# A change to a kernel

A Trainium2 kernel in raw Bass. Each change is traced through the code before it is run; then its result is given, and at the end why.

## The inputs

From the reference program:

~~~python
kernel_name = 'mk_metaformer_d4_conv_nchw256_r4_7f0809'
~~~

The reference program's inputs, by name, type and shape:

~~~text
x: float32 [8, 64, 32, 32]
L0_conv_w_qkv: float32 [768, 64]
L0_conv_w_out: float32 [64, 256]
L0_conv_b_out: float32 [64]
L0_ffn_Wg: float32 [64, 8]
L0_ffn_bg: float32 [8]
L0_ffn_W1: float32 [8, 64, 256]
L0_ffn_b1: float32 [8, 256]
L0_ffn_W2: float32 [8, 256, 64]
L0_ffn_b2: float32 [8, 64]
L1_conv_W: float32 [64, 64]
L1_conv_b: float32 [64]
L1_ffn_gate_w: float32 [64, 8]
L1_ffn_gate_b: float32 [8]
L1_ffn_W1: float32 [8, 64, 128]
L1_ffn_b1: float32 [8, 128]
L1_ffn_W2: float32 [8, 128, 64]
L1_ffn_b2: float32 [8, 64]
L2_conv_ln_w: float32 [64]
L2_conv_ln_b: float32 [64]
L2_conv_skip_scale: float32 [1]
L2_conv_proj_w: float32 [64, 64]
L2_conv_proj_b: float32 [64]
L2_conv_W_in: float32 [8, 66]
L2_conv_conv_w: float32 [48, 1, 3]
L2_conv_conv_b: float32 [48]
L2_conv_dt_bias: float32 [2]
L2_conv_A_log: float32 [2]
L2_conv_D: float32 [2]
L2_conv_rms_w: float32 [16]
L2_conv_W_out: float32 [16, 8]
L2_ffn_Wg: float32 [64, 8]
L2_ffn_bg: float32 [8]
L2_ffn_W1: float32 [8, 64, 256]
L2_ffn_b1: float32 [8, 256]
L2_ffn_W2: float32 [8, 256, 64]
L2_ffn_b2: float32 [8, 64]
L3_conv_w_reduce: float32 [64, 64]
L3_conv_w_span: float32 [9, 64]
L3_conv_gamma: float32 [64]
L3_conv_beta: float32 [64]
L3_ffn_Wr: float32 [64, 8]
L3_ffn_br: float32 [8]
L3_ffn_ln_g: float32 [8, 64]
L3_ffn_ln_b: float32 [8, 64]
L3_ffn_W1: float32 [8, 64, 256]
L3_ffn_b1: float32 [8, 256]
L3_ffn_W2: float32 [8, 256, 64]
L3_ffn_b2: float32 [8, 64]
~~~

## The kernel

This version passes the check below. Parts that the changes do not touch are left out, as marked.

~~~python
from contextlib import ExitStack
import numpy as np
import concourse.bass as bass
from concourse import mybir
FP32 = mybir.dt.float32
BF16 = mybir.dt.bfloat16
ALU = mybir.AluOpType
ACT = mybir.ActivationFunctionType
AX = mybir.AxisListType
B, C, S = 8, 64, 1024
R = 2
P = R * C
Q = B // R
T = 512
NT = Q * S // T
E = 8
TOK = 128
NG = Q * S // TOK
JS = S // TOK
PARTS = 3
GW = PARTS * R * E
SPLIT, DM, DIN, DST, NH, HD = 8, 8, 16, 16, 2, 8
TAPS = 3
# ... lines 24 to 29 stand in the diff
    sizes = [("ident", P), ("center", P), ("mean64", P), ("ones64", P), ("mean16", P),
             ("pairs", P), ("heads", P), ("rank", E), ("eps5", 1), ("eps6", 1), ("ones", P),
             ("l0_wkT", 256), ("l0_wvT", 256), ("l0_wq", 128), ("l0_woT", 128), ("l0_bo", 1),
             ("l1_wT", C), ("l1_b", C)]
# ... lines 34 to 40 stand in the diff
              ("l3_g", E), ("l3_b", E)]
    at, out = 0, {}
    for name, n in sizes:
# ... lines 44 to 49 left out
        self.sem, self.base = sem, 0
    def at(self, n):
        return n + self.base
class Chain:
    def __init__(self, eng, count, start=0):
        self.eng, self.count, self.start, self.n = eng, count, start, 0
    def step(self, ins):
        self.n += 1
        ins.then_inc(self.count.sem, 1)
        self.eng.wait_ge(self.count.sem, self.count.at(self.start + self.n))
def build(nc, x_dram, w_dram, sel_dram, out_dram, stages):
    ctx = ExitStack()
    with ctx:
# ... lines 63 to 65 left out
        def count(name):
            counts.append(Count(ctx.enter_context(nc.semaphore(name))))
            return counts[-1]
        X = sb("X", [P, Q * S])
        XN = sb("XN", [P, Q * S])
# ... lines 71 to 75 left out
        scratch = [nc.dram_tensor(f"scratch_{k}", (B, P, S), FP32, kind="Internal").ap() for k in "zxbc"]
        ys_dram = nc.dram_tensor("scratch_y", (B, P, S), FP32, kind="Internal").ap()
        PS = ctx.enter_context(nc.psum_tensor("PS", [P, 8, T], FP32))
        def w(name, lo=0, hi=None, rows=slice(None)):
            at, n = COLS[name]
            return W[rows, at + lo:at + (n if hi is None else hi)]
        def apart(eng):
            eng.wait_ge(loaded.sem, CREDIT + 64)
        def half(r):
            return slice(r * C, (r + 1) * C)
        class Arena:
            def __init__(self):
                self.used = 0
            def take(self, *shape):
                n = int(np.prod(shape))
                ap = ARENA[:, self.used:self.used + n]
                self.used += n
                assert self.used <= 23600, self.used
                if len(shape) == 2:
                    ap = ap.rearrange("p (a b) -> p a b", b=shape[1])
                if len(shape) == 3:
                    ap = ap.rearrange("p (a b c) -> p a b c", b=shape[1], c=shape[2])
                return ap
# ... lines 99 to 123 left out
        a_b1 = count("a_b1")
        a_b1copy = count("a_b1copy")
        a_ctx = count("a_ctx")
# ... lines 127 to 149 stand in the diff
        b_reduced = count("b_reduced")
        b_total = count("b_total")
        c_bc = count("c_bc")
# ... lines 153 to 169 left out
        m_cleared = count("m_cleared")
        m_dt = count("m_dt")
        m_input = count("m_input")
        m_proj = count("m_proj")
        m_rate = count("m_rate")
        m_silu = count("m_silu")
# ... lines 176 to 181 stand in the diff
        o_mean = count("o_mean")
        o_normed = count("o_normed")
        o_out = count("o_out")
# ... lines 185 to 202 left out
        with nc.Block() as block:
            @block.sync
            def _(sp):
                xv = x_dram.rearrange("(q r) c s -> (r c) q s", r=R)
                for r in range(R):
                    src = x_dram.rearrange("(q r) c s -> r c q s", r=R)[r]
                    sp.dma_start(X[half(r), :].rearrange("c (q s) -> c q s", q=Q), src).then_inc(loaded.sem, 16)
# ... lines 210 to 213 left out
            def _(pool):
                for c in counts:
                    pool.sem_inc(c.sem, CREDIT)
# ... lines 217 to 219 left out
        with nc.Block() as block:
            @block.vector
            def _(dve):
                nc.vector.tensor_copy(IDB[:, :], w("ident")).then_inc(stored.sem, 1)
                dve.wait_ge(stored.sem, stored.at(1))
        def tile(buf, t):
            return buf[:, bass.ds(t * T, T)]
        def layer_norm(dst, src, eps, affine=None):
            a = Arena()
            SQ, LOG, INV, NRM = a.take(2, T), a.take(2, T), a.take(2, T), a.take(2, T)
            with nc.Block() as block:
                @block.tensor
                def _(pe):
                    with pe.Fori(0, NT // 2) as i:
# ... lines 234 to 237 left out
                        for k in range(2):
                            pe.wait_ge(ln_squared.sem, ln_squared.at(i * 2 + (k + 1)))
                            nc.tensor.matmul(PS[:, 2 + k, :], w("mean64"), SQ[:, k, :],
# ... lines 241 to 246 stand in the diff
                            nc.scalar.activation(SQ[:, k, :], PS[:, k, :], ACT.Square)\
                                .then_inc(ln_squared.sem, 1)
                        for k in range(2):
                            act.wait_ge(ln_varied.sem, ln_varied.at(i * 2 + (k + 1)))
                            nc.scalar.activation(LOG[:, k, :], PS[:, 2 + k, :], ACT.Ln, bias=w(eps))\
# ... lines 252 to 257 left out
                def _(dve):
                    with dve.Fori(0, NT // 2) as i:
                        for k in range(2):
                            dve.wait_ge(ln_inverted.sem, ln_inverted.at(i * 2 + (k + 1)))
                            if affine is None:
                                nc.vector.tensor_tensor(tile(dst, i * 2 + k), PS[:, k, :], INV[:, k, :],
                                                        ALU.mult).then_inc(ln_normed.sem, 1)
                            else:
                                nc.vector.tensor_tensor(NRM[:, k, :], PS[:, k, :], INV[:, k, :],
                                                        ALU.mult).then_inc(ln_scaled.sem, 1)
# ... lines 268 to 276 left out
        def gate(layer, over_all):
# ... lines 278 to 281 left out
            PT = a.take(NG, GW // 2).rearrange("p a b -> p (a b)").bitcast(BF16)\
# ... lines 283 to 288 left out
            with nc.Block() as block:
                @block.tensor
                def _(pe):
# ... lines 292 to 297 left out
                    for t in range(NT):
                        if t >= 2:
                            pe.wait_ge(g_rows.sem, g_rows.at(t - 1))
                        bank = PS[0:GW, 2 + t % 2, 0:T // 2].bitcast(BF16)
                        for j in range(T // TOK):
                            last = nc.tensor.transpose(bank[:, j * TOK:(j + 1) * TOK],
                                                       PTW[:, t * (T // TOK) + j, :], IDB[:, :])
# ... lines 305 to 310 stand in the diff
                    nc.scalar.activation(D, D, ACT.Exp).then_inc(g_exp.sem, 1)
                    act.wait_ge(g_cleared.sem, g_cleared.at(1))
                    for t in range(NT):
                        act.wait_ge(g_turned.sem, g_turned.at(t + 1))
                        nc.scalar.copy(WT[0:GW, t * T:(t + 1) * T],
                                       PS[0:GW, 2 + t % 2, 0:T // 2].bitcast(BF16)).then_inc(g_rows.sem, 1)
                @block.gpsimd
                def _(pool):
                    nc.gpsimd.memset(ROWS[:, 0:2 * S], 0.0).then_inc(g_cleared.sem, 1)
# ... lines 320 to 364 left out
        def experts(layer):
# ... lines 366 to 368 left out
            XS, H = a.take(2, T), a.take(2, R * T)
            WB, TMP, SUM = a.take(2, T), a.take(2, T), a.take(2, T)
            with nc.Block() as block:
                @block.sync
                def _(sp):
                    with sp.Fori(0, NT // 2) as i:
                        for k in range(2):
                            sp.wait_ge(e_hidden.sem, e_hidden.at((i * 2 + k) * NB))
                            sp.dma_start(XS[:, k, :], tile(XN, i * 2 + k)).then_inc(e_input.sem, 16)
# ... lines 378 to 410 left out
                def _(act):
                    with act.Fori(0, NT // 2) as i:
                        for k in range(2):
                            t = i * 2 + k
                            for b in range(NB):
                                act.wait_ge(e_hidden.sem, e_hidden.at(t * NB + (b + 1)))
                                nc.scalar.activation(
                                    H[:, b % 2, :], PS[:, (b % 2) * R:(b % 2) * R + R, :].rearrange("p a b -> p (a b)"),
                                    ACT.Gelu, bias=w(layer + "_b1", b, b + 1)).then_inc(e_gelu.sem, 1)
                @block.vector
                def _(dve):
                    with dve.Fori(0, NT // 2) as i:
                        for k in range(2):
                            t = i * 2 + k
                            for e in range(E):
# ... lines 426 to 431 left out
                                nc.vector.scalar_tensor_tensor(
                                    TMP[:, e % 2, :] if e else SUM[:, k, :], PS[:, 4 + e % 2, :],
                                    w(layer + "_b2", e, e + 1), WB[:, e % 2, :],
                                    ALU.add, ALU.mult).then_inc(e_scaled.sem, 1)
# ... lines 436 to 452 left out
            for c in (e_weight, e_wcopy, e_out, e_scaled):
                c.base += NT * E
            e_added.base += NT * (E - 1)
# ... lines 456 to 464 stand in the diff
                    with sp.Fori(0, Q) as q:
                        sp.wait_ge(a_out.sem, a_out.at(q * 2))
                        sp.dma_start(XS, XN[:, bass.ds(q * S, S)]).then_inc(a_input.sem, 16)
                @block.tensor
# ... lines 469 to 531 stand in the diff
                                          start=True, stop=True)
# ... lines 533 to 580 stand in the diff
                            v.scalar_tensor_tensor(xt, PS[:, 4 + h, :], w("l0_bo"), xt, ALU.add, ALU.add)\
                                .then_inc(a_done.sem, 1)
        def similarity():
            a = Arena()
            XS, SQ, RN, XH = a.take(S), a.take(S), a.take(S), a.take(S)
            TT, RL, R2 = a.take(R, JS, C), a.take(R, S), a.take(R, S)
            with nc.Block() as block:
                @block.sync
                def _(sp):
                    with sp.Fori(0, Q) as q:
                        sp.wait_ge(s_mixed.sem, s_mixed.at(q * (JS * R)))
                        sp.dma_start(XS, XN[:, bass.ds(q * S, S)]).then_inc(s_input.sem, 16)
                @block.tensor
                def _(pe):
                    mm = nc.tensor.matmul
                    with pe.Fori(0, Q) as q:
# ... lines 597 to 608 left out
                        def similar(m):
                            for r in range(R):
                                pe.wait_ge(s_relu.sem, s_relu.at(q * (JS * R) + max(m * R + r - 1, 0)))
# ... lines 612 to 615 left out
                        def mix(m):
                            if m == 0:
                                pe.wait_ge(s_tcopy.sem, s_tcopy.at((q + 1) * R))
                            for r in range(R):
                                pe.wait_ge(s_power.sem, s_power.at(q * (JS * R) + (m * R + r + 1)))
# ... lines 621 to 625 left out
                        for m in range(1, JS):
                            similar(m)
                            mix(m - 1)
# ... lines 629 to 634 stand in the diff
                        step = Chain(act, s_root, q * 2).step
                        act.wait_ge(s_chain.sem, s_chain.at(q + 1))
                        step(nc.scalar.activation(SQ, RN, ACT.Ln))
                        step(nc.scalar.activation(SQ, SQ, ACT.Exp, scale=-0.5))
                        for m in range(JS):
                            for r in range(R):
                                act.wait_ge(s_sim.sem, s_sim.at(q * (JS * R) + (m * R + r + 1)))
                                act.wait_ge(s_power.sem, s_power.at(q * (JS * R) + max(m * R + r - 1, 0)))
# ... lines 643 to 646 left out
                def _(dve):
                    v = nc.vector
                    with dve.Fori(0, Q) as q:
# ... lines 650 to 658 left out
                        v.tensor_tensor(XH, XS, SQ, ALU.mult).then_inc(s_unit.sem, 1)
                        for m in range(JS):
                            for r in range(R):
                                dve.wait_ge(s_relu.sem, s_relu.at(q * (JS * R) + (m * R + r + 1)))
                                if m:
                                    dve.wait_ge(s_mixed.sem, s_mixed.at(q * (JS * R) + (m * R + r - 1)))
                                v.tensor_tensor(R2[:, r, :], RL[:, r, :], RL[:, r, :], ALU.mult)\
                                    .then_inc(s_power.sem, 1)
                        dve.wait_ge(s_mixed.sem, s_mixed.at((q + 1) * (JS * R)))
                        for h in range(2):
                            xt = X[:, bass.ds(q * S + h * T, T)]
                            v.tensor_tensor(xt, PS[:, 6 + h, :], xt, ALU.add).then_inc(s_done.sem, 1)
# ... lines 671 to 698 stand in the diff
                    for q in range(Q):
                        for h in range(2):
# ... lines 701 to 729 stand in the diff
                    step(f(EXPA, ABS, ACT.Exp, scale=-1.0))
                    step(f(LN1, EXPA, ACT.Ln, bias=1.0))
# ... lines 732 to 755 stand in the diff
                                         ALU.add, ALU.max))
# ... lines 757 to 762 stand in the diff
            XP, U, ST, Z, YS, LAST = (a.take(2, TM), a.take(3, TM), a.take(3, TM), a.take(2, TM),
                                      a.take(2, TM), a.take(2, DST))
            DXP = a.take(2, TM)
            DT, DEC, CARRY = ROWS[:, 0:S], ROWS[:, S:2 * S], ROWS[:, 2 * S:2 * S + P]
            x_rows = scratch[1].rearrange("b (g p) s -> (b g) p s", p=HD)
            y_rows = ys_dram.rearrange("b (g p) s -> (b g) p s", p=HD)
            for th in range(S // TM):
                now = slice(th * TM, (th + 1) * TM)
                with nc.Block() as block:
# ... lines 772 to 806 left out
                    def _(dve):
                        v = nc.vector
                        dve.wait_ge(c_bc.sem, c_bc.at(4 * 16))
                        with dve.Fori(0, HD // 2) as i:
                            for k in range(2):
# ... lines 812 to 816 left out
                                def scan(n):
# ... lines 818 to 825 left out
                                    v.tensor_tensor_scan(ST[:, j % 3, :], DEC[:, now], U[:, j % 3, :], first,
                                                         ALU.mult, ALU.add).then_inc(c_scan.sem, 1)
# ... lines 828 to 838 left out
                                if th == 0:
                                    dve.wait_ge(c_kept.sem, c_kept.at((p + 1) * DST))
                                    v.tensor_scalar(CARRY[:, bass.ds(p * DST, DST)], LAST[:, k, :], 1.0, None,
                                                    ALU.mult).then_inc(c_carry.sem, 1)
# ... lines 843 to 852 left out
                                    nc.tensor.matmul(PS[:, k, :], w("ident"), Z[:, j % 2, :], start=n == 0,
                                                     stop=n == DST - 1).then_inc(c_sum.sem, 1)
                    @block.scalar
                    def _(act):
                        with act.Fori(0, HD // 2) as i:
                            for k in range(2):
# ... lines 859 to 867 left out
                                nc.scalar.copy(YS[:, k, :], PS[:, k, :]).then_inc(c_ycopy.sem, 1)
# ... lines 869 to 878 left out
        def mamba_gate():
            a = Arena()
            YL, XL, ZL, G, SQ, ROOT, YN = (a.take(R, S) for _ in range(7))
            WO = a.take(C)
            with nc.Block() as block:
# ... lines 884 to 892 left out
                def _(pe):
                    mm = nc.tensor.matmul
                    with pe.Fori(0, Q) as q:
# ... lines 896 to 903 left out
                        for r in range(R):
                            n = q * R + r
                            pe.wait_ge(o_normed.sem, o_normed.at(n + 1))
                            for h in range(2):
                                last = mm(PS[half(r), 4 + h, :], WO, YN[:, r, h * T:(h + 1) * T],
                                          start=True, stop=True)
# ... lines 910 to 915 stand in the diff
                            act.wait_ge(o_gated.sem, o_gated.at(n + 1))
                            nc.scalar.activation(SQ[:, r, :], G[:, r, :], ACT.Square).then_inc(o_squared.sem, 1)
                            act.wait_ge(o_mean.sem, o_mean.at(n + 1))
                            step = Chain(act, o_root, n * 2).step
# ... lines 920 to 924 left out
                def _(dve):
                    v = nc.vector
                    v.tensor_scalar(WO, w("m_wout"), w("m_rms"), None, ALU.mult).then_inc(o_done.sem, 1)
                    with dve.Fori(0, Q) as q:
                        for r in range(R):
# ... lines 930 to 934 left out
                            v.tensor_tensor(G[:, r, :], G[:, r, :], ZL[:, r, :], ALU.mult).then_inc(o_gated.sem, 1)
# ... lines 936 to 945 left out
        def mamba_output():
            with nc.Block() as block:
# ... lines 948 to 953 left out
                            nc.tensor.matmul(PS[:, k, :], w("m_proj"), tile(XN, t), start=True, stop=True)\
                                .then_inc(p_out.sem, 1)
                @block.vector
                def _(dve):
                    with dve.Fori(0, NT // 2) as i:
                        for k in range(2):
                            t = i * 2 + k
                            dve.wait_ge(p_out.sem, p_out.at(t + 1))
                            nc.vector.scalar_tensor_tensor(tile(X, t), PS[:, k, :], w("m_projb"), tile(X, t),
                                                           ALU.add, ALU.add).then_inc(p_done.sem, 1)
        def involution():
            a = Arena()
            RR, RN = a.take(Q * S), a.take(Q * S)
            XP = a.take(PAD, PAD)
            TMP, SUM = a.take(2, T), a.take(2, T)
            TOTAL, NEGM, SS, SD, SCALE, SHIFT = (a.take(1) for _ in range(6))
            ROWS_T = T // IMG
            with nc.Block() as block:
                @block.tensor
                def _(pe):
                    mm = nc.tensor.matmul
# ... lines 975 to 977 left out
                    for src, done in ((TOTAL, 1), (SS, 2)):
                        pe.wait_ge(b_total.sem, b_total.at(done))
                        mm(PS[:, 0, 0:1], w("pairs"), src, start=True, stop=True).then_inc(b_moment.sem, 1)
                @block.scalar
                def _(act):
# ... lines 983 to 987 left out
                    f(RN, RR, ACT.Square, bias=NEGM, accum_out=SS).then_inc(b_total.sem, 1)
                    act.wait_ge(b_moment.sem, b_moment.at(2))
                    f(SD, PS[:, 0, 0:1], ACT.Sqrt, bias=w("eps5")).then_inc(b_total.sem, 1)
# ... lines 991 to 1054 left out
        def fold_gains():
            a = Arena()
            SHIFTED = a.take(E * 2)
            with nc.Block() as block:
# ... lines 1059 to 1065 left out
                def _(dve):
# ... lines 1067 to 1069 left out
                    for e in range(E):
                        v.tensor_scalar(w("L3_w1", e * 256, (e + 1) * 256), w("L3_w1", e * 256, (e + 1) * 256),
                                        w("l3_g", e, e + 1), None, ALU.mult).then_inc(f_done.sem, 1)
# ... lines 1073 to 1096 left out
def packed(inputs):
# ... lines 1098 to 1100 left out
    def put(name, a, rows=slice(None)):
        at, n = COLS[name]
        W[rows, at:at + n] = a.reshape(a.shape[0], n)
    p = _np.arange(P)
    eye = _np.eye(P, dtype=_np.float32)
    same = (p[:, None] // C == p[None, :] // C).astype(_np.float32)
# ... lines 1107 to 1133 left out
    for name, blocks in HIDDEN.items():
# ... lines 1135 to 1138 left out
        put(name + "_b1", g["b1"].reshape(E * blocks, 128).T)
        put(name + "_w2", g["W2"].reshape(E * blocks, 128, C).transpose(1, 0, 2))
        put(name + "_b2", both(g["b2"].T))
    m = {k[8:]: v for k, v in f.items() if k.startswith("L2_conv_")}
    put("m_lnw", both(m["ln_w"][:, None]))
# ... lines 1144 to 1151 stand in the diff
        for r in range(R):
            for s in range(SPLIT):
                wdt[r, s, :, q, q * R + r, s] = m["W_in"][:, 4 * DIN:]
    put("m_wdt", wdt.reshape(P, Q * P))
    put("m_dtb", _np.tile(m["dt_bias"][:, None], (P // NH, 1)))
# ... lines 1157 to 1196 left out
~~~

## The check

Each version is built for the chip and then run in the instruction-level simulator with its race detector on. The run must end, and the outputs must be finite and agree with the reference within bounds. A version can fail by a data race, a semaphore race, a deadlock, NaN or inf, wrong values, a read of memory that it has not written, or a refusal by the build. The simulator fills memory that was never written with NaN and refuses most reads of bytes that still belong to an earlier tile.

## Change 1, to the kernel above

~~~diff
--- before.py
+++ after.py
@@ -24,6 +24,7 @@
 WIN3 = 9
 IMG = 32
 PAD = IMG + 2
+LN_EXP = "natural_log_exp_and_others"
 CREDIT = 2
 HIDDEN = {"L0": 2, "L1": 1, "L2": 2, "L3": 2}
 def columns():
@@ -34,7 +35,7 @@
     for name, blocks in HIDDEN.items():
         sizes += [(name + "_wg", R * E), (name + "_bg", E), (name + "_w1", E * blocks * 128),
                   (name + "_w2", E * blocks * C), (name + "_b1", E * blocks), (name + "_b2", E)]
-    sizes += [("m_lnw", 1), ("m_lnb", 1), ("m_win", 4 * P), ("m_cw", TAPS * 3 * DIN),
+    sizes += [("m_lnw", 1), ("m_lnb", 1), ("m_win", 4 * P), ("m_cw", TAPS * 3),
               ("m_cb", 3), ("m_wdt", Q * P), ("m_dtb", 1), ("m_alog", 1), ("m_d", 1),
               ("m_rms", 1), ("m_wout", C), ("m_skip", 1), ("m_proj", P), ("m_projb", 1),
               ("i_wr", P), ("i_ws", WIN3 * P), ("i_gamma", 1), ("i_beta", 1),
@@ -127,23 +128,19 @@
         a_ctxcopy = count("a_ctxcopy")
         a_done = count("a_done")
         a_exp = count("a_exp")
-        a_gn = count("a_gn")
-        a_gnt = count("a_gnt")
-        a_gntcopy = count("a_gntcopy")
         a_input = count("a_input")
         a_inv = count("a_inv")
         a_k = count("a_k")
-        a_kt = count("a_kt")
         a_maxed = count("a_maxed")
         a_mt = count("a_mt")
         a_mtcopy = count("a_mtcopy")
-        a_ones = count("a_ones")
         a_out = count("a_out")
-        a_row = count("a_row")
-        a_rowcopy = count("a_rowcopy")
         a_sums = count("a_sums")
         a_turned = count("a_turned")
         a_xt = count("a_xt")
+        a_xturned = count("a_xturned")
+        a_pt = count("a_pt")
+        a_gt = count("a_gt")
         b_chain = count("b_chain")
         b_cleared = count("b_cleared")
         b_moment = count("b_moment")
@@ -176,6 +173,8 @@
         m_soft = count("m_soft")
         m_stored = [count(f"m_stored{k}") for k in range(2)]
         m_taps = count("m_taps")
+        m_raw = count("m_raw")
+        m_conv = count("m_conv")
         o_done = count("o_done")
         o_gated = count("o_gated")
         o_input = [count(f"o_input{k}") for k in range(2)]
@@ -241,6 +240,7 @@
                                              start=True, stop=True).then_inc(ln_varied.sem, 1)
                 @block.scalar
                 def _(act):
+                    act.preload_act_table_set(LN_EXP)
                     with act.Fori(0, NT // 2) as i:
                         for k in range(2):
                             act.wait_ge(ln_centered.sem, ln_centered.at(i * 2 + (k + 1)))
@@ -305,6 +305,7 @@
                         last.then_inc(g_turned.sem, 1)
                 @block.scalar
                 def _(act):
+                    act.preload_act_table_set(LN_EXP)
                     act.wait_ge(g_exp.sem, g_exp.at(1))
                     if over_all:
                         nc.scalar.activation(EX, EX, ACT.Exp).then_inc(g_exp.sem, 1)
@@ -456,9 +457,12 @@
             e_fold.base += NT
         def linear_attention():
             a = Arena()
-            XS, PT, XT = a.take(S), a.take(JS, 256), a.take(JS, R, C + 1)
-            NM, ROW, RS, GN, GNT = a.take(2), a.take(256), a.take(2), a.take(2, C), a.take(256)
-            CT, B1S, MT = a.take(2, P), a.take(2, C), a.take(C)
+            XS, PC, PT, XT = a.take(S), a.take(2, S), a.take(R, JS, 2 * P), a.take(JS, R, C)
+            NM, SUM, GT, CT = a.take(2 * R), a.take(2 * R), a.take(2 * P), a.take(2 * R, P)
+            B1S, MT = a.take(2 * R, C), a.take(C)
+            NU = 2 * R
+            def wide(bank, n=2):
+                return PS[:, bank:bank + n, :].rearrange("p a b -> p (a b)")
             with nc.Block() as block:
                 @block.sync
                 def _(sp):
@@ -469,63 +473,61 @@
                 def _(pe):
                     mm = nc.tensor.matmul
                     with pe.Fori(0, Q) as q:
+                        def k_of(u):
+                            r, b = divmod(u, 2)
+                            pe.wait_ge(a_exp.sem, a_exp.at(q * NU + max(u - 1, 0)))
+                            for h in range(2):
+                                last = mm(PS[:, 2 * (u % 2) + h, :], w("l0_wkT", b * P, (b + 1) * P, half(r)),
+                                          XS[half(r), h * T:(h + 1) * T], start=True, stop=True)
+                            last.then_inc(a_k.sem, 1)
+                        def turn(u):
+                            pe.wait_ge(a_exp.sem, a_exp.at(q * NU + (u + 1)))
+                            pe.wait_ge(a_pt.sem, a_pt.at(q * NU + u))
+                            for j in range(JS):
+                                last = nc.tensor.transpose(PS[:, 4 + j // 4, (j % 4) * TOK:(j % 4 + 1) * TOK],
+                                                           PC[:, u % 2, j * TOK:(j + 1) * TOK], w("ident"))
+                            last.then_inc(a_turned.sem, 1)
                         pe.wait_ge(a_input.sem, a_input.at((q + 1) * 16))
                         pe.wait_ge(a_done.sem, a_done.at(q * 2))
+                        k_of(0)
+                        k_of(1)
                         for j in range(JS):
-                            last = nc.tensor.transpose(PS[:, 4 + j // 4, (j % 4) * TOK:(j % 4 + 1) * TOK],
+                            last = nc.tensor.transpose(PS[:, 6 + j // 4, (j % 4) * TOK:(j % 4 + 1) * TOK],
                                                        XS[:, j * TOK:(j + 1) * TOK], w("ident"))
-                        last.then_inc(a_turned.sem, 1)
+                        last.then_inc(a_xturned.sem, 1)
+                        turn(0)
+                        k_of(2)
+                        turn(1)
+                        k_of(3)
+                        turn(2)
+                        turn(3)
+                        pe.wait_ge(a_xt.sem, a_xt.at(q + 1))
+                        pe.wait_ge(a_pt.sem, a_pt.at((q + 1) * NU))
+                        for j in range(JS):
+                            for r in range(R):
+                                last = mm(PS[half(r), 6, 0:2 * P], XT[:, j, r, :], PT[:, r, j, :],
+                                          start=j == 0, stop=j == JS - 1)
+                        last.then_inc(a_sums.sem, 1)
+                        pe.wait_ge(a_gt.sem, a_gt.at(q + 1))
                         for r in range(R):
-                            n = q * R + r
                             for b in range(2):
-                                pe.wait_ge(a_maxed.sem, a_maxed.at(n * 2 + b))
-                                for h in range(2):
-                                    last = mm(PS[:, h, :], w("l0_wkT", b * P, (b + 1) * P, half(r)),
-                                              XS[half(r), h * T:(h + 1) * T], start=True, stop=True)
-                                last.then_inc(a_k.sem, 1)
-                            pe.wait_ge(a_maxed.sem, a_maxed.at((n + 1) * 2))
-                            for b in range(2):
-                                last = mm(PS[r * C:r * C + 1, 6, b * P:(b + 1) * P], NM[:, b:b + 1], w("ident"),
-                                          start=True, stop=True)
-                            last.then_inc(a_row.sem, 1)
-                            pe.wait_ge(a_rowcopy.sem, a_rowcopy.at(n + 1))
-                            for j in range(JS):
-                                pe.wait_ge(a_exp.sem, a_exp.at(n * JS + max(j - 1, 0)))
-                                mm(PS[:, 2 + j % 2, 0:256], XS[half(r), j * TOK:(j + 1) * TOK],
-                                   w("l0_wkT", 0, 256, half(r)), start=True, stop=False)
-                                mm(PS[:, 2 + j % 2, 0:256], w("ones", 0, P, slice(r * C, r * C + 1)),
-                                   ROW[r * C:r * C + 1, :], start=False, stop=True).then_inc(a_kt.sem, 1)
-                            pe.wait_ge(a_exp.sem, a_exp.at((n + 1) * JS))
-                            pe.wait_ge(a_xt.sem, a_xt.at(q + 1))
-                            for b in range(2):
-                                for j in range(JS):
-                                    last = mm(PS[:, 7, b * (C + 1):(b + 1) * (C + 1)],
-                                              PT[:, j, b * P:(b + 1) * P], XT[:, j, r, :],
-                                              start=j == 0, stop=j == JS - 1)
-                            last.then_inc(a_sums.sem, 1)
-                            apart(pe)
-                            pe.wait_ge(a_gn.sem, a_gn.at(n + 1))
-                            for b in range(2):
-                                last = nc.tensor.transpose(PS[0:C, 0, b * P:(b + 1) * P], GN[:, b, :], w("ident"))
-                            last.then_inc(a_gnt.sem, 1)
-                            pe.wait_ge(a_gntcopy.sem, a_gntcopy.at(n + 1))
-                            for b in range(2):
-                                last = mm(PS[:, 1, b * P:(b + 1) * P], w("l0_wvT", b * P, (b + 1) * P, slice(0, C)),
-                                          GNT[0:C, b * P:(b + 1) * P], start=True, stop=True)
-                            last.then_inc(a_ctx.sem, 1)
-                            pe.wait_ge(a_ctxcopy.sem, a_ctxcopy.at(n + 1))
-                            for b in range(2):
-                                last = mm(PS[:, 6, b * C:(b + 1) * C], CT[:, b, :], w("l0_woT", b * C, (b + 1) * C),
-                                          start=True, stop=True)
-                            last.then_inc(a_b1.sem, 1)
-                            pe.wait_ge(a_b1copy.sem, a_b1copy.at(n + 1))
-                            for b in range(2):
-                                last = mm(PS[half(r), 2, 0:C], w("l0_wq", b * C, (b + 1) * C), B1S[:, b, :],
+                                u = r * 2 + b
+                                last = mm(PS[:, 7, u * P:(u + 1) * P], w("l0_wvT", b * P, (b + 1) * P, half(r)),
+                                          GT[half(r), b * P:(b + 1) * P], start=True, stop=True)
+                        last.then_inc(a_ctx.sem, 1)
+                        pe.wait_ge(a_ctxcopy.sem, a_ctxcopy.at(q + 1))
+                        for u in range(NU):
+                            last = mm(PS[:, 6, u * C:(u + 1) * C], CT[:, u, :],
+                                      w("l0_woT", (u % 2) * C, (u % 2 + 1) * C), start=True, stop=True)
+                        last.then_inc(a_b1.sem, 1)
+                        pe.wait_ge(a_b1copy.sem, a_b1copy.at(q + 1))
+                        for b in range(2):
+                            for r in range(R):
+                                last = mm(PS[half(r), 7, 0:C], w("l0_wq", b * C, (b + 1) * C), B1S[:, r * 2 + b, :],
                                           start=b == 0, stop=b == 1)
-                            last.then_inc(a_mt.sem, 1)
-                            if r == R - 1:
-                                apart(pe)
-                            pe.wait_ge(a_mtcopy.sem, a_mtcopy.at(n + 1))
+                        last.then_inc(a_mt.sem, 1)
+                        apart(pe)
+                        pe.wait_ge(a_mtcopy.sem, a_mtcopy.at(q + 1))
                         for h in range(2):
                             for r in range(R):
                                 last = mm(PS[half(r), 4 + h, :], MT[half(r), :], XS[half(r), h * T:(h + 1) * T],
@@ -533,48 +535,54 @@
                             last.then_inc(a_out.sem, 1)
                 @block.scalar
                 def _(act):
+                    act.preload_act_table_set(LN_EXP)
                     with act.Fori(0, Q) as q:
-                        for r in range(R):
-                            for j in range(JS):
-                                act.wait_ge(a_kt.sem, a_kt.at((q * R + r) * JS + (j + 1)))
-                                nc.scalar.activation(PT[:, j, :], PS[:, 2 + j % 2, 0:256], ACT.Exp)\
-                                    .then_inc(a_exp.sem, 1)
+                        for u in range(NU):
+                            act.wait_ge(a_maxed.sem, a_maxed.at(q * NU + (u + 1)))
+                            act.wait_ge(a_turned.sem, a_turned.at(q * NU + max(u - 1, 0)))
+                            if u == 0:
+                                act.wait_ge(a_b1copy.sem, a_b1copy.at(q))
+                            nc.scalar.activation(PC[:, u % 2, :], wide(2 * (u % 2)), ACT.Exp,
+                                                 bias=NM[:, u:u + 1], accum_out=SUM[:, u:u + 1])\
+                                .then_inc(a_exp.sem, 1)
+                            if u == 1:
+                                act.wait_ge(a_xturned.sem, a_xturned.at(q + 1))
+                                nc.scalar.copy(XT, wide(6).rearrange("p (j r c) -> p j r c", r=R, c=C))\
+                                    .then_inc(a_xt.sem, 1)
                 @block.vector
                 def _(dve):
                     v = nc.vector
-                    v.memset(XT[:, :, :, C:C + 1], 1.0).then_inc(a_ones.sem, 1)
-                    dve.wait_ge(a_ones.sem, a_ones.at(1))
                     with dve.Fori(0, Q) as q:
-                        dve.wait_ge(a_turned.sem, a_turned.at(q + 1))
-                        v.tensor_copy(XT[:, :, :, 0:C],
-                                      PS[:, 4:6, :].rearrange("p a (j r c) -> p (a j) r c", r=R, c=C))\
-                            .then_inc(a_xt.sem, 1)
-                        for r in range(R):
-                            n = q * R + r
-                            for b in range(2):
-                                dve.wait_ge(a_k.sem, a_k.at(n * 2 + (b + 1)))
-                                v.tensor_reduce(NM[:, b:b + 1], PS[:, 0:2, :].rearrange("p a b -> p (a b)"),
-                                                AX.X, ALU.max, negate=True).then_inc(a_maxed.sem, 1)
-                            dve.wait_ge(a_row.sem, a_row.at(n + 1))
-                            v.tensor_copy(ROW[r * C:r * C + 1, :], PS[r * C:r * C + 1, 6, 0:256])\
-                                .then_inc(a_rowcopy.sem, 1)
-                            dve.wait_ge(a_sums.sem, a_sums.at(n + 1))
-                            G = PS[:, 7, 0:2 * (C + 1)].rearrange("p (b c) -> p b c", b=2)
-                            v.reciprocal(RS, G[:, :, C]).then_inc(a_inv.sem, 1)
-                            dve.wait_ge(a_inv.sem, a_inv.at(n + 1))
-                            v.tensor_tensor(GN, G[:, :, 0:C], RS.unsqueeze(2).to_broadcast([P, 2, C]), ALU.mult)\
-                                .then_inc(a_gn.sem, 1)
-                            dve.wait_ge(a_gnt.sem, a_gnt.at(n + 1))
-                            v.tensor_copy(GNT[0:C, :], PS[0:C, 0, 0:256]).then_inc(a_gntcopy.sem, 1)
-                            dve.wait_ge(a_ctx.sem, a_ctx.at(n + 1))
-                            v.tensor_tensor(CT, PS[:, 1, 0:256].rearrange("p (b d) -> p b d", b=2),
-                                            w("heads").unsqueeze(1).to_broadcast([P, 2, P]), ALU.mult)\
-                                .then_inc(a_ctxcopy.sem, 1)
-                            dve.wait_ge(a_b1.sem, a_b1.at(n + 1))
-                            v.tensor_copy(B1S, PS[:, 6, 0:2 * C].rearrange("p (b c) -> p b c", b=2))\
-                                .then_inc(a_b1copy.sem, 1)
-                            dve.wait_ge(a_mt.sem, a_mt.at(n + 1))
-                            v.tensor_copy(MT[half(r), :], PS[half(r), 2, 0:C]).then_inc(a_mtcopy.sem, 1)
+                        def maximum(u):
+                            dve.wait_ge(a_k.sem, a_k.at(q * NU + (u + 1)))
+                            v.tensor_reduce(NM[:, u:u + 1], wide(2 * (u % 2)), AX.X, ALU.max, negate=True)\
+                                .then_inc(a_maxed.sem, 1)
+                        def keep(u):
+                            r, b = divmod(u, 2)
+                            dve.wait_ge(a_turned.sem, a_turned.at(q * NU + (u + 1)))
+                            v.tensor_copy(PT[:, r, :, b * P:(b + 1) * P],
+                                          wide(4).rearrange("p (j d) -> p j d", d=P)).then_inc(a_pt.sem, 1)
+                        maximum(0)
+                        maximum(1)
+                        for u in range(NU):
+                            keep(u)
+                            if u + 2 < NU:
+                                maximum(u + 2)
+                        dve.wait_ge(a_exp.sem, a_exp.at((q + 1) * NU))
+                        v.reciprocal(SUM, SUM).then_inc(a_inv.sem, 1)
+                        dve.wait_ge(a_sums.sem, a_sums.at(q + 1))
+                        v.tensor_copy(GT, PS[:, 6, 0:2 * P]).then_inc(a_gt.sem, 1)
+                        dve.wait_ge(a_ctx.sem, a_ctx.at(q + 1))
+                        v.tensor_tensor(CT, PS[:, 7, :].rearrange("p (b d) -> p b d", b=NU),
+                                        w("heads").unsqueeze(1).to_broadcast([P, NU, P]), ALU.mult)\
+                            .then_inc(a_ctxcopy.sem, 1)
+                        dve.wait_ge(a_b1.sem, a_b1.at(q + 1))
+                        dve.wait_ge(a_inv.sem, a_inv.at(q + 1))
+                        v.tensor_tensor(B1S, PS[:, 6, 0:NU * C].rearrange("p (b c) -> p b c", b=NU),
+                                        SUM.unsqueeze(2).to_broadcast([P, NU, C]), ALU.mult)\
+                            .then_inc(a_b1copy.sem, 1)
+                        dve.wait_ge(a_mt.sem, a_mt.at(q + 1))
+                        v.tensor_copy(MT, PS[:, 7, 0:C]).then_inc(a_mtcopy.sem, 1)
                         for h in range(2):
                             dve.wait_ge(a_out.sem, a_out.at(q * 2 + (h + 1)))
                             xt = X[:, bass.ds(q * S + h * T, T)]
@@ -629,6 +637,7 @@
                         mix(JS - 1)
                 @block.scalar
                 def _(act):
+                    act.preload_act_table_set(LN_EXP)
                     with act.Fori(0, Q) as q:
                         act.wait_ge(s_input.sem, s_input.at((q + 1) * 16))
                         nc.scalar.activation(SQ, XS, ACT.Square).then_inc(s_squared.sem, 1)
@@ -671,28 +680,26 @@
         TM = T
         def mamba_project():
             a = Arena()
-            XS, WK, OUT = a.take(S + TAPS - 1), a.take(TAPS, 3 * P), a.take(2, S)
+            XS, RAW, ACC, OUT = a.take(S), a.take(2, S + TAPS - 1), a.take(2, S), a.take(2, S)
             ABS, EXPA, LN1, POS, A = a.take(S), a.take(S), a.take(S), a.take(S), a.take(1)
             DT, DEC = ROWS[:, 0:S], ROWS[:, S:2 * S]
-            NU = R * 4
+            UNITS = [(r, k) for r in range(R) for k in (1, 2, 3, 0)]
+            NU, NC = len(UNITS), R * 3
             with nc.Block() as block:
                 @block.sync
                 def _(sp):
-                    sp.wait_ge(m_cleared.sem, m_cleared.at(1))
                     with sp.Fori(0, Q) as q:
                         sp.wait_ge(m_proj.sem, m_proj.at(q * NU))
-                        sp.dma_start(XS[:, TAPS - 1:], XN[:, bass.ds(q * S, S)]).then_inc(m_input.sem, 16)
-                        for r in range(R):
-                            for k in range(4):
-                                u = r * 4 + k
-                                sp.wait_ge(m_silu.sem, m_silu.at(q * NU + (u + 1)))
-                                sp.dma_start(scratch[k][bass.ds(q * R + r, 1), :, :].rearrange("a p s -> (a p) s"),
-                                             OUT[:, u % 2, :]).then_inc(m_stored[u % 2].sem, 16)
+                        sp.dma_start(XS, XN[:, bass.ds(q * S, S)]).then_inc(m_input.sem, 16)
+                        for u, (r, k) in enumerate(UNITS):
+                            sp.wait_ge(m_silu.sem, m_silu.at(q * NU + (u + 1)))
+                            sp.dma_start(scratch[k][bass.ds(q * R + r, 1), :, :].rearrange("a p s -> (a p) s"),
+                                         OUT[:, u % 2, :]).then_inc(m_stored[u % 2].sem, 16)
                     for k in range(2):
                         sp.wait_ge(m_stored[k].sem, m_stored[k].at(Q * NU // 2 * 16))
                 @block.gpsimd
                 def _(pool):
-                    nc.gpsimd.memset(XS[:, 0:TAPS - 1], 0.0).then_inc(m_cleared.sem, 1)
+                    nc.gpsimd.memset(RAW[:, :, 0:TAPS - 1], 0.0).then_inc(m_cleared.sem, 1)
                 @block.tensor
                 def _(pe):
                     mm = nc.tensor.matmul
@@ -701,29 +708,19 @@
                             last = mm(PS[:, 4 + h, :], w("m_wdt", q * P, (q + 1) * P),
                                       XN[:, q * S + h * T:q * S + (h + 1) * T], start=q == 0, stop=q == Q - 1)
                     last.then_inc(m_dt.sem, 1)
-                    pe.wait_ge(m_taps.sem, m_taps.at(TAPS))
                     with pe.Fori(0, Q) as q:
                         pe.wait_ge(m_input.sem, m_input.at((q + 1) * 16))
-                        for r in range(R):
-                            for k in range(4):
-                                u = r * 4 + k
-                                pe.wait_ge(m_silu.sem, m_silu.at(q * NU + max(u - 1, 0)))
-                                for h in range(2):
-                                    out = PS[:, 2 * (u % 2) + h, :]
-                                    if k == 0:
-                                        last = mm(out, w("m_win", 0, P, half(r)),
-                                                  XS[half(r), TAPS - 1 + h * T:TAPS - 1 + (h + 1) * T],
-                                                  start=True, stop=True)
-                                    else:
-                                        for tap in range(TAPS):
-                                            last = mm(out, WK[half(r), tap, (k - 1) * P:k * P],
-                                                      XS[half(r), tap + h * T:tap + (h + 1) * T],
-                                                      start=tap == 0, stop=tap == TAPS - 1)
-                                last.then_inc(m_proj.sem, 1)
+                        for u, (r, k) in enumerate(UNITS):
+                            pe.wait_ge(m_raw.sem, m_raw.at(q * NU + (u - 1)))
+                            for h in range(2):
+                                last = mm(PS[:, 2 * (u % 2) + h, :], w("m_win", k * P, (k + 1) * P, half(r)),
+                                          XS[half(r), h * T:(h + 1) * T], start=True, stop=True)
+                            last.then_inc(m_proj.sem, 1)
                 @block.scalar
                 def _(act):
                     f = nc.scalar.activation
                     dt_psum = PS[:, 4:6, :].rearrange("p a b -> p (a b)")
+                    act.preload_act_table_set(LN_EXP)
                     act.wait_ge(m_dt.sem, m_dt.at(1))
                     step = Chain(act, m_soft).step
                     step(f(ABS, dt_psum, ACT.Abs, bias=w("m_dtb")))
@@ -732,24 +729,37 @@
                     step(f(A, w("m_alog"), ACT.Exp))
                     act.wait_ge(m_rate.sem, m_rate.at(3))
                     f(DEC, DT, ACT.Exp, scale=A).then_inc(m_soft.sem, 1)
+                    act.wait_ge(m_cleared.sem, m_cleared.at(1))
+                    def silu(q, u):
+                        r, k = UNITS[u]
+                        act.wait_ge(m_stored[u % 2].sem, m_stored[u % 2].at((q * (NU // 2) + u // 2) * 16))
+                        if k:
+                            act.wait_ge(m_conv.sem, m_conv.at(q * NC + (r * 3 + k)))
+                            f(OUT[:, u % 2, :], ACC[:, (r * 3 + k - 1) % 2, :], ACT.Silu,
+                              bias=w("m_cb", k - 1, k)).then_inc(m_silu.sem, 1)
+                        else:
+                            act.wait_ge(m_proj.sem, m_proj.at(q * NU + (u + 1)))
+                            f(OUT[:, u % 2, :], PS[:, 2 * (u % 2):2 * (u % 2) + 2, :].rearrange("p a b -> p (a b)"),
+                              ACT.Silu).then_inc(m_silu.sem, 1)
+                    act.preload_act_table(ACT.Silu)
                     with act.Fori(0, Q) as q:
-                        for r in range(R):
-                            for k in range(4):
-                                u = r * 4 + k
+                        for u, (r, k) in enumerate(UNITS):
+                            if k:
+                                n = r * 3 + k - 1
                                 act.wait_ge(m_proj.sem, m_proj.at(q * NU + (u + 1)))
-                                act.wait_ge(m_stored[u % 2].sem, m_stored[u % 2].at((q * (NU // 2) + u // 2) * 16))
-                                bias = w("m_cb", k - 1, k) if k else 0.0
-                                f(OUT[:, u % 2, :], PS[:, 2 * (u % 2):2 * (u % 2) + 2, :].rearrange("p a b -> p (a b)"),
-                                  ACT.Silu, bias=bias).then_inc(m_silu.sem, 1)
+                                act.wait_ge(m_conv.sem, m_conv.at(q * NC + max(n - 1, 0)))
+                                f(RAW[:, n % 2, TAPS - 1:], PS[:, 2 * (u % 2):2 * (u % 2) + 2, :]
+                                  .rearrange("p a b -> p (a b)"), ACT.Copy).then_inc(m_raw.sem, 1)
+                                if k > 1:
+                                    silu(q, u - 1)
+                            else:
+                                silu(q, u - 1)
+                                silu(q, u)
+                                act.wait_ge(m_silu.sem, m_silu.at(q * NU + (u + 1)))
+                                act.sem_inc(m_raw.sem, 1)
                 @block.vector
                 def _(dve):
                     v = nc.vector
-                    for tap in range(TAPS):
-                        cw = w("m_cw", tap * 3 * DIN, (tap + 1) * 3 * DIN).rearrange("p (k f) -> p k f", f=DIN)
-                        v.tensor_tensor(WK[:, tap, :].rearrange("p (k s f) -> p k s f", s=SPLIT, f=DIN),
-                                        w("m_win", P).rearrange("p (k s f) -> p k s f", s=SPLIT, f=DIN),
-                                        cw.unsqueeze(2).to_broadcast([P, 3, SPLIT, DIN]), ALU.mult)\
-                            .then_inc(m_taps.sem, 1)
                     dve.wait_ge(m_soft.sem, m_soft.at(1))
                     step = Chain(dve, m_rate).step
                     step(v.tensor_scalar(POS, PS[:, 4:6, :].rearrange("p a b -> p (a b)"), w("m_dtb"), 0.0,
@@ -757,6 +767,26 @@
                     dve.wait_ge(m_soft.sem, m_soft.at(4))
                     step(v.tensor_tensor(DT, POS, LN1, ALU.add))
                     step(v.tensor_scalar(A, A, -1.0, None, ALU.mult))
+                    with dve.Fori(0, Q) as q:
+                        for u, (r, k) in enumerate(UNITS):
+                            if k == 0:
+                                continue
+                            n = r * 3 + k - 1
+                            raw, acc = RAW[:, n % 2, :], ACC[:, n % 2, :]
+                            dve.wait_ge(m_raw.sem, m_raw.at(q * NU + (u + 1)))
+                            dve.wait_ge(m_silu.sem, m_silu.at(q * NU + max(u - 1, 0)))
+                            step = Chain(dve, m_taps, (q * NC + n) * (TAPS - 1)).step
+                            for tap in range(TAPS):
+                                cw = w("m_cw", (k - 1) * TAPS + tap, (k - 1) * TAPS + tap + 1)
+                                if tap == 0:
+                                    step(v.tensor_scalar(acc, raw[:, 0:S], cw, None, ALU.mult))
+                                else:
+                                    ins = v.scalar_tensor_tensor(acc, raw[:, tap:tap + S], cw, acc,
+                                                                 ALU.mult, ALU.add)
+                                    if tap < TAPS - 1:
+                                        step(ins)
+                                    else:
+                                        ins.then_inc(m_conv.sem, 1)
         def mamba_scan():
             a = Arena()
             BT, CT = a.take(DST, TM), a.take(DST, TM)
@@ -910,6 +940,7 @@
                             last.then_inc(o_out.sem, 1)
                 @block.scalar
                 def _(act):
+                    act.preload_act_table_set(LN_EXP)
                     with act.Fori(0, Q) as q:
                         for r in range(R):
                             n = q * R + r
@@ -1144,8 +1175,7 @@
     put("m_lnb", both(m["ln_b"][:, None]))
     win = _np.stack([diagonal(m["W_in"][:, k * DIN:(k + 1) * DIN], SPLIT) for k in range(4)], 1)
     put("m_win", both(win))
-    cw = m["conv_w"][:, 0, :].T.reshape(1, TAPS * 3 * DIN)
-    put("m_cw", _np.tile(cw, (P, 1)))
+    put("m_cw", _np.tile(m["conv_w"].reshape(3, DIN, TAPS).transpose(1, 0, 2).reshape(DIN, -1), (SPLIT, 1)))
     put("m_cb", _np.tile(m["conv_b"].reshape(3, DIN).T, (SPLIT, 1)))
     wdt = _np.zeros((R, SPLIT, DM, Q, B, SPLIT, NH), _np.float32)
     for q in range(Q):
~~~

### Trace

1. Hunks in order.
- `LN_EXP`, and `preload_act_table_set(LN_EXP)` before six ScalarE streams; no memory touched.
- `m_cw` shrinks from 144 to 9 columns.
- Semaphores: seven removed, five added (`a_xturned`, `a_pt`, `a_gt`, `m_raw`, `m_conv`); the count falls.
- `linear_attention` arena: `PC`, `PT`, `XT`, `NM`, `SUM`, `GT`, `CT`, `B1S`, `MT`.
- Attention PE: `k_of` banks 0-3, `turn` banks 4-5, X transposes banks 6-7, sums bank 6, ctx bank 7, b1 bank 6, mt bank 7.
- Attention ScalarE: Exp with `accum_out`, copy into `XT`. VectorE: `maximum`, `keep`, in-place reciprocal.
- `mamba_project`: `RAW`, `ACC`, order `UNITS`, convolution moved to VectorE.
- Host packing of `m_cw`.

2. Space. Attention: 1024+2048+4096+1024+4+4+256+512+256+64 = 9288 elements. Mamba: 1024+2052+2048+2048+4096+1 = 11269. Both are far below 23600.

3. Credit. `pool.sem_inc(c.sem, CREDIT)` raises every count by 2 and `at` adds `base`; the line setting `base` is left out. `m_raw.at(q * NU + (u - 1))` is `at(-1)` at q=0, u=0. With the credit in the base this is 1, already met, and at q≥1 it is positive.

4. Attention, banks 0-3. `k_of(u)` writes banks 2(u%2), +1 after `a_exp.at(q*4 + max(u-1,0))`. u=2 needs exp 0 done, the last reader of banks 0-1; u=3 needs exp 1. u=0 and u=1 need 4q, all of the previous trip. `maximum(u)` reads after `a_k`, and the Exp waits on `a_maxed.at(q*4+u+1)`, so VectorE and ScalarE never share the bank. Closed by that wait.

5. `PC`, `NM`, `SUM`. Exp u overwrites `PC[:, u%2]` after `a_turned.at(q*4 + max(u-1,0))`: u=2 needs turn 0, u=0 all earlier turns. `NM[:, u]` is rewritten after `a_k`, which follows `a_exp.at(4q)`. `SUM` is inverted after `a_exp.at((q+1)*4)`, read by the `B1S` multiply after `a_inv`, and rewritten only after `a_b1copy.at(q)`; that wait stands before u=0 and blocks ScalarE's queue for the later units too.

6. Banks 4-5. `turn(u)` waits `a_pt.at(q*4+u)`, so `keep(u-1)` has read them; turn 0 stands behind `a_done.at(q*2)`. The final matmuls into banks 4+h follow `a_pt.at((q+1)*4)`. `keep` of the next trip rewrites `PT` after `a_turned`, which fires on later PE matmuls; the Trainium skill, page "PSUM — Partial Sum Buffer", states matmuls start and complete in program order, so the sums have finished.

7. Deadlock? PE order: k0, k1, X turns, turn0 (exp0), k2 (exp0), turn1 (exp1, pt 1), k3, turn2 (exp2, pt 2), turn3. VectorE: max0, max1, keep0, max2 (k2), keep1, max3, keep2, keep3. ScalarE: exp0, exp1, copy, exp2 (max2, turn0), exp3 (max3, turn1). Every wait points to something issued earlier; no cycle.

8. Banks 6-7, readers. X transposes follow `a_done`, after `a_mtcopy`. Sums overwrite bank 6 after `a_xt`; ctx writes bank 7 after `a_gt`; b1 rewrites bank 6 after `a_ctxcopy` (so after the `GT` copy); mt writes bank 7 after `a_b1copy`. `XT` is rewritten after `a_xturned` of the next trip. All ordered.

9. Interleaved groups. Sums: `PS[half(r), 6, 0:256]`, r=0 on partitions 0-63, r=1 on 64-127, both with `start=j == 0`. The zero region is bank × written quadrants, so the two groups do not clear each other; both use all 128 rows, so they differ only as column tiles, which may share a bank. The mt matmuls have the same shape: K=128, outputs in `half(r)`. Fine. b1: four single matmuls, K=128, nothing accumulates.

10. The ctx matmuls. `mm(PS[:, 7, u*P:(u+1)*P], w("l0_wvT", ..., half(r)), GT[half(r), ...])`: operands start at partition 0 for r=0 and 64 for r=1, K=64, output on all 128 partitions of bank 7.
- u=0,1: row tile 0, columns 0-255. u=2,3: row tile 64, columns 256-511.
- Is anything between u=1 and u=2? The loop holds no wait, and only `last` increments `a_ctx`.
- The same PSUM page says different row tiles may not access one bank at the same time, software must synchronise them, and two such writes into one bank × quadrant raise the collision; disjoint columns do not help. Program order of completion does not stop overlap, since the Trainium skill, page "TensorE: Matmul & The Clock Gate", shows row tiles starting about 4 ns apart and running concurrently.
- All four quadrants of bank 7 are shared. The old code used `slice(0, C)` only and waited between the r trips. This is a PSUM bank conflict at q=0.

11. Other row-tile neighbours. `k_of(0)`, `k_of(1)` are both r=0. `k_of(2)` (r=1, banks 0-1) follows exp 0, hence k0's completion. The final matmuls use different row tiles but outputs in different quadrants `half(r)`. One `apart(pe)` before the transposes is removed; it waits `loaded` at `CREDIT + 64`, met once the loads are in. The printed lines do not show its purpose.

12. Values. G^T lands as [(r c), d] in `GT`; `wvT` rows `half(r)` contract c, giving [e, d], masked by `heads`; `CT` as lhsT gives [d, c], scaled by 1/`SUM` per partition d, unit u. Consistent. The packing of `l0_wvT` rows 64-127 is left out.

13. Mamba PE. `m_raw` gains one per unit: copy for k≠0, `sem_inc` after the `m_silu` wait for k=0. Unit u waits count q*8+u-1, i.e. unit u-2, the previous reader of its banks. At u=4 (r=1, banks 0-1) count 3 means unit 2 copied; different row tiles use different banks or are ordered. The `sem_inc` is ordered by the preceding wait on the Silu's completion.

14. Mamba buffers. `RAW[n%2]` is rewritten after `m_conv.at(q*6 + max(n-1,0))`: conv n-2 done. `ACC[n%2]`: conv n waits `m_silu.at(q*8 + max(u-1,0))`. u=2, n=2: count 1, silu 0 read slot 0. u=4, n=3: count 3, silu 1 done. u=5, n=4, slot 0: count 4 covers silu 2. u=6, n=5: count 5 covers silu 4 (n=3). Silu increments come in order u=0..7, matching the stores. The pad columns are cleared before `act.wait_ge(m_cleared...)`, and VectorE reads them after `m_raw`. silu(u-1) waits `m_conv` r*3+k = n+1, produced once raw u-1 exists; no cycle. `XS` reload waits `m_proj.at(q*8)`. `m_cw` has 128 rows (8×16) of 9 columns, index (k-1)*3+tap, agreeing with the reader.

15. Weighing. Counts, space and waits close in steps 2-9, 13 and 14. Step 10 stands: four back-to-back matmuls from two row tiles into bank 7 with no wait between them, on the first trip of the attention stage and on every schedule. The forecast is a PSUM bank conflict reported as a data race.

Verdict before the run: it fails with a data race (chance of passing: 35 in 100).

### Result

The version failed with a data race.

~~~text
PsumBankConflict: PSUM bank conflict (core 0): PE WRITE(PS) and the earlier PE WRITE(PS) both use PSUM bank 7, partitions 0-31, and nothing orders them: the earlier instruction is PE instruction #82 and engine PE is only synchronized with PE instructions through #80. PSUM collision: two Tensor Engine matmuls from different row tiles (stationary operands at SBUF partitions 0 and 64, tiling mode 64x128) write the same PSUM bank quadrant (partitions 0-127 and 0-127) without ordering. The PE array runs different row tiles of one tiling mode concurrently; on trn2 this is NRT error 1004 (PSUM_COLLISION) at 4 or more fp32 columns per matmul and silently wrong sums at 1-2 columns.
Prior Instruction I-449 :  PE Matmult out=[dt.float32@PS_set+3712:[[4096, 128], [1, 128]]] in=[dt.float32@ARENA_set+8328:[[23600, 64], [1, 128]], dt.float32@W_set+1418:[[15401, 64], [1, 128]]] start_tensor_calc=True stop_tensor_calc=True tile_size=(64, 128) tile_position=(0, 0) 
Current Instruction I-450 :  PE Matmult out=[dt.float32@PS_set+3840:[[4096, 128], [1, 128]]] in=[dt.float32@ARENA_set+1518600:[[23600, 64], [1, 128]], dt.float32@W_set+986954:[[15401, 64], [1, 128]]] start_tensor_calc=True stop_tensor_calc=True tile_size=(64, 128) tile_position=(64, 0) 
~~~

## Trying a fix

Step 10 already found this fault: I-449 is the u=1 ctx matmul, row tile (0, 0), and I-450 is u=2, row tile (64, 0), both in bank 7. A completion wait on `a_ctx` between the two r groups must separate them; the VectorE count follows.

~~~diff
--- before.py
+++ after.py
@@ -511,9 +511,10 @@
                         pe.wait_ge(a_gt.sem, a_gt.at(q + 1))
                         for r in range(R):
+                            pe.wait_ge(a_ctx.sem, a_ctx.at(q * R + r))
                             for b in range(2):
                                 u = r * 2 + b
                                 last = mm(PS[:, 7, u * P:(u + 1) * P], w("l0_wvT", b * P, (b + 1) * P, half(r)),
                                           GT[half(r), b * P:(b + 1) * P], start=True, stop=True)
-                        last.then_inc(a_ctx.sem, 1)
+                            last.then_inc(a_ctx.sem, 1)
                         pe.wait_ge(a_ctxcopy.sem, a_ctxcopy.at(q + 1))
                         for u in range(NU):
@@ -573,5 +574,5 @@
                         dve.wait_ge(a_sums.sem, a_sums.at(q + 1))
                         v.tensor_copy(GT, PS[:, 6, 0:2 * P]).then_inc(a_gt.sem, 1)
-                        dve.wait_ge(a_ctx.sem, a_ctx.at(q + 1))
+                        dve.wait_ge(a_ctx.sem, a_ctx.at((q + 1) * R))
                         v.tensor_tensor(CT, PS[:, 7, :].rearrange("p (b d) -> p b d", b=NU),
                                         w("heads").unsqueeze(1).to_broadcast([P, NU, P]), ALU.mult)\
~~~

`a_ctx` now rises once per r, on u=1 and u=3, so u=2 starts after u=1 has completed. VectorE waits for both increments before the `CT` multiply. The u=3 increment comes after the PE wait that does not count it, so no semaphore race or deadlock follows. Space is unchanged. What remains open is a fault hidden so far: the left-out packing of `l0_wvT` rows 64-127, the removed `apart(pe)`, or the new convolution. Chance of passing: 77 in 100.

The patched version passed the check.

The run confirms that the `a_ctx` wait orders the two row tiles and that the outputs agree; the patched version was not run on a chip. The patch cures the fault and gives up the overlap of u=2 with u=1. At r=0 its wait is already met. The cause says a completion wait "must separate them", yet writing r=1 to a bank already read out, such as bank 4, would also do.

## Why change 1 failed

The deciding rule is in the Trainium skill, page "PSUM — Partial Sum Buffer": different row tiles may not use one bank × quadrant at once, and software must order them.

In the passing kernel the ctx matmuls used `slice(0, C)` for both r, a single row tile, with waits between the r trips.

By that page a chip would be harmed too: 128 fp32 columns per matmul lies in the error 1004 range (not run).

The trace in hindsight. Step 10 decided it, and it holds.

Three steps rested on left-out lines: step 3 (the line setting `base`), step 11 (the loads behind `CREDIT + 64`), and step 12 (the packing of `l0_wvT` rows 64-127). The patched version leaves all three as they are, so the simulator check accepts them; that settles nothing about the chip. No second fault showed.

To carry over. When a change merges per-half matmuls into one unbroken run, list for each the start partition of its operands and its output bank and quadrants. Two row tiles of one tiling mode writing the same bank × quadrant need separate banks, separate quadrants, or a completion wait or an explicit drain that orders one after the other, even at disjoint columns.
